# Retuning the prologue of the edge pipeline: how many first-turn groups read raw x rows, and how many steps overlap the node-table build

A Trainium2 kernel in raw Bass, reviewed for correctness before it was run.

## The reference

~~~python
import numpy as np
import jax
import jax.numpy as jnp
def _softmax(x, axis=-1):
    return jax.nn.softmax(x, axis=axis)
def _gelu(x):
    return jax.nn.gelu(x, approximate=True)
def _silu(x):
    return jax.nn.silu(x)
def _sigmoid(x):
    return jax.nn.sigmoid(x)
def _layernorm(x, axis=-1, eps=1e-05):
    m = jnp.mean(x, axis=axis, keepdims=True)
    v = jnp.var(x, axis=axis, keepdims=True)
    return (x - m) / jnp.sqrt(v + eps)
def _scatter_add(tgt, idx, src, axis=0):
    return tgt.at[idx].add(src)
def _segment_sum(src, seg, n):
    return jax.ops.segment_sum(src, seg, n)
kernel_name = 'mk_gnn_resnorm_d1_gnn_r8_602edb'
def setup_inputs(seed: int=0):
    np.random.seed(seed)
    _w = jnp.asarray
    def _rec_inputs():
        import jax
        import jax.numpy as jnp
        _gk = jax.random.key(seed)
        x = -0.0003713 + 1 * jax.random.normal(jax.random.fold_in(_gk, 1), (6250, 128), jnp.float32)
        _s = jax.random.randint(jax.random.fold_in(_gk, 2), (50000,), 0, 6250, jnp.int32)
        _d = jax.random.randint(jax.random.fold_in(_gk, 3), (50000,), 0, 6250, jnp.int32)
        _loop = jnp.arange(6250, dtype=jnp.int32)
        src = jnp.concatenate([_s, _d, _loop])
        dst = jnp.concatenate([_d, _s, _loop])
        _o = jnp.argsort(dst, stable=True)
        src = src[_o]
        dst = dst[_o]
        edge_attr_64 = 0.000102155 + 1.00015 * jax.random.normal(jax.random.fold_in(_gk, 11), (106250, 64), jnp.float32)
        edge_weight = jax.random.uniform(jax.random.fold_in(_gk, 13), (106250,), jnp.float32, 0.0, 0.999999)
        return (x, src, dst, edge_attr_64, edge_weight)
    x, src, dst, edge_attr_64, edge_weight = _rec_inputs()
    def _L0_gnn_setup():
        import jax, jax.numpy as jnp
        import numpy as np
        N_NODES = 12500
        N_EDGES = 62500
        IN_CH = 128
        EDGE_CH = 64
        def _glorot(key, shape):
            fan_in, fan_out = (shape[0], shape[1])
            lim = (6.0 / (fan_in + fan_out)) ** 0.5
            return jax.random.uniform(key, shape, jnp.float32, -lim, lim)
        key = jax.random.key(seed)
        ks = jax.random.split(key, 14)
        x = jax.random.normal(ks[0], (N_NODES, IN_CH), jnp.float32)
        edge_index = jax.random.randint(ks[1], (2, N_EDGES), 0, N_NODES, jnp.int64)
        edge_attr = jax.random.normal(ks[2], (N_EDGES, EDGE_CH), jnp.float32)
        timestamps = jax.random.uniform(ks[3], (N_EDGES,), jnp.float32)
        We1 = _glorot(ks[4], (EDGE_CH, 2 * EDGE_CH))
        be1 = jnp.zeros((2 * EDGE_CH,), jnp.float32)
        We2 = _glorot(ks[5], (2 * EDGE_CH, IN_CH))
        be2 = jnp.zeros((IN_CH,), jnp.float32)
        Wt = _glorot(ks[6], (1, IN_CH))
        bt = jnp.zeros((IN_CH,), jnp.float32)
        Wn1 = _glorot(ks[7], (2 * IN_CH, IN_CH))
        bn1 = jnp.zeros((IN_CH,), jnp.float32)
        Wn2 = _glorot(ks[8], (IN_CH, IN_CH))
        bn2 = jnp.zeros((IN_CH,), jnp.float32)
        return {'x': x, 'edge_index': edge_index, 'edge_attr': edge_attr, 'timestamps': timestamps, 'We1': We1, 'be1': be1, 'We2': We2, 'be2': be2, 'Wt': Wt, 'bt': bt, 'Wn1': Wn1, 'bn1': bn1, 'Wn2': Wn2, 'bn2': bn2}
    _L0_gnn_all = _L0_gnn_setup()
    _L0_gnn_in = {k: v for k, v in _L0_gnn_all.items() if k in ('We1', 'be1', 'We2', 'be2', 'Wt', 'bt', 'Wn1', 'bn1', 'Wn2', 'bn2')}
    del _L0_gnn_all
    return {'x': x, 'src': src, 'dst': dst, 'edge_attr_64': edge_attr_64, 'edge_weight': edge_weight, 'L0_gnn_We1': _L0_gnn_in['We1'], 'L0_gnn_be1': _L0_gnn_in['be1'], 'L0_gnn_We2': _L0_gnn_in['We2'], 'L0_gnn_be2': _L0_gnn_in['be2'], 'L0_gnn_Wt': _L0_gnn_in['Wt'], 'L0_gnn_bt': _L0_gnn_in['bt'], 'L0_gnn_Wn1': _L0_gnn_in['Wn1'], 'L0_gnn_bn1': _L0_gnn_in['bn1'], 'L0_gnn_Wn2': _L0_gnn_in['Wn2'], 'L0_gnn_bn2': _L0_gnn_in['bn2']}
def reference(x, src, dst, edge_attr_64, edge_weight, L0_gnn_We1, L0_gnn_be1, L0_gnn_We2, L0_gnn_be2, L0_gnn_Wt, L0_gnn_bt, L0_gnn_Wn1, L0_gnn_bn1, L0_gnn_Wn2, L0_gnn_bn2):
    import jax
    import jax.numpy as jnp
    def _L0_gnn_ref(x, edge_index, edge_attr, timestamps, We1, be1, We2, be2, Wt, bt, Wn1, bn1, Wn2, bn2):
        import jax, jax.numpy as jnp
        import numpy as np
        N_NODES = 12500
        N_EDGES = 62500
        IN_CH = 128
        EDGE_CH = 64
        def _glorot(key, shape):
            fan_in, fan_out = (shape[0], shape[1])
            lim = (6.0 / (fan_in + fan_out)) ** 0.5
            return jax.random.uniform(key, shape, jnp.float32, -lim, lim)
        ts = timestamps[:, None]
        ef = jax.nn.relu(edge_attr @ We1 + be1) @ We2 + be2
        tw = jax.nn.sigmoid(ts @ Wt + bt)
        ef = ef * tw
        row, col = (edge_index[0], edge_index[1])
        combined = jnp.concatenate([x[row], ef], axis=1)
        msg = jax.nn.relu(combined @ Wn1 + bn1) @ Wn2 + bn2
        out = jax.ops.segment_sum(msg, col, num_segments=x.shape[0])
        return out + x
    edge_index = jnp.stack([src, dst])
    x = _layernorm(x + _L0_gnn_ref(x, edge_index, edge_attr_64, edge_weight, L0_gnn_We1, L0_gnn_be1, L0_gnn_We2, L0_gnn_be2, L0_gnn_Wt, L0_gnn_bt, L0_gnn_Wn1, L0_gnn_bn1, L0_gnn_Wn2, L0_gnn_bn2), axis=-1)
    return x
_drawn_inputs = setup_inputs
def setup_inputs(seed=0):
    import zlib
    import numpy as np
    out = dict(_drawn_inputs(seed))
    spreads = {'L0_gnn_be1': (0.0, 0.1),
     'L0_gnn_be2': (0.0, 0.1),
     'L0_gnn_bt': (0.0, 0.678),
     'L0_gnn_bn1': (0.0, 0.1),
     'L0_gnn_bn2': (0.0, 0.1)}
    factors = {'edge_weight': 8.0, 'L0_gnn_Wt': 7.903}
    for name, (base, spread) in spreads.items():
        noise = np.random.default_rng([zlib.crc32(name.encode()), seed]).standard_normal(out[name].shape)
        drawn = base * np.exp(spread * noise) if base else spread * noise
        out[name] = jnp.asarray(drawn.astype(out[name].dtype))
    for name, factor in factors.items():
        out[name] = (out[name] * factor).astype(out[name].dtype)
    return out
~~~

## The kernel before

This version passed the check below.

~~~python
from contextlib import ExitStack
import concourse.bass as bass
from concourse import mybir
ALU = mybir.AluOpType
ACT = mybir.ActivationFunctionType
AX_X = mybir.AxisListType.X
F32 = mybir.dt.float32
BF16 = mybir.dt.bfloat16
I32 = mybir.dt.int32
DVE_ENGINE = mybir.EngineType.DVE
PE_ENGINE = mybir.EngineType.PE
P = 128
TILES = 4
GE = TILES * P
SG = 4
SE = SG * GE
W = 64
EPS = 1e-5
NT = 125
BT = 4
XCH = 10
PARTS = 3
ORDER = [0, 2, 1, 3]
def gnn_kernel(nc, x, src, dst, edge_attr, edge_weight, We1, be1, We2, be2, Wt, bt, Wn1, bn1, Wn2, bn2, out):
    N, C = x.shape
    E, F = edge_attr.shape
    SUPERS = 1 + E // SE
    G = SUPERS * SG
    SHARED = SUPERS * SE - E
    BODY = 2 * SG
    TURNS = SUPERS // 2
    RAW = BODY - 3
    EARLY = 2
    ROWS = [P, G - P]
    NTILES = N // NT
    BLOCKS = [(t, min(BT, NTILES - t)) for t in range(0, NTILES, BT)]
    CHUNKS = NTILES // XCH
    ZERO = -(-(N + W) // len(BLOCKS))
    assert C == P and F == 64 and E % SE and SUPERS % 2 == 0 and P < G <= 2 * P
    assert N % NT == 0 and NTILES % XCH == 0 and 0 < SHARED <= GE
    table = nc.dram_tensor("node_table", (N, C), F32).ap()
    t_parts = nc.dram_tensor("t_parts", (PARTS, G, GE), BF16).ap()
    spans_dram = nc.dram_tensor("spans_dram", (G, 2), I32).ap()
    with ExitStack() as ctx:
        def sb(name, shape, dt=F32):
            return ctx.enter_context(nc.sbuf_tensor(name, shape, dt))
        def psum(name, shape):
            return ctx.enter_context(nc.psum_tensor(name, shape, F32))
        def sem(name):
            return ctx.enter_context(nc.semaphore(name))
        ident = sb("ident", [P, P])
        ones_parts = sb("ones_parts", [PARTS, P], BF16)
        node_ids = sb("node_ids", [P, N + W])
        we1 = sb("we1", [P, C])
        we2 = sb("we2", [P, C])
        wn1 = sb("wn1", [P, 2, C])
        wn2 = sb("wn2", [P, C])
        be1_c, be2_c, wt_c, bt_c = (sb(n, [P, 1]) for n in ("be1_c", "be2_c", "wt_c", "bt_c"))
        bn1_all = sb("bn1_all", [P, C])
        bn2_all = sb("bn2_all", [P, C])
        x_sb = sb("x_sb", [NT, NTILES, C])
        table_sb = sb("table_sb", [NT, 3, BT, C])
        sums = sb("sums", [P, N + W])
        counts = sb("counts", [P, N + W])
        zero_c = sb("zero_c", [P, 1])
        stats = sb("stats", [NT, NTILES, 6])
        mean_var = sb("mean_var", [NT, NTILES, 2])
        std, rstd, shift = (sb(n, [NT, NTILES]) for n in ("std", "rstd", "shift"))
        eps_c = sb("eps_c", [P, 1])
        src_rows = sb("src_rows", [P, 2, GE], I32)
        dst_rows = sb("dst_rows", [P, 2, GE], I32)
        t_split = sb("t_split", [P, 2, PARTS, GE], BF16)
        span_f = sb("span_f", [P, 2, 2])
        span_i = sb("span_i", [P, 2, 2], I32)
        src_e = sb("src_e", [P, G + BODY, TILES])
        dst_e = sb("dst_e", [P, G, TILES])
        spans = sb("spans", [1, G, 2], I32)
        widths = sb("widths", [1, G])
        widest = sb("widest", [1, SUPERS], I32)
        ea = [sb(f"ea{i}", [P, SG, TILES * F]) for i in range(2)]
        tp = [sb(f"tp{i}", [PARTS, SG, GE], BF16) for i in range(2)]
        idx = [sb(f"idx{i}", [P, SG * TILES], I32) for i in range(2)]
        eaT = sb("eaT", [P, 2, 2, P])
        h1 = sb("h1", [P, 2, 2, GE // 2])
        tw = sb("tw", [P, 2, GE])
        efw = sb("efw", [P, 2, GE])
        gathered = sb("gathered", [P, BODY, GE])
        xgT = sb("xgT", [P, GE])
        pre = sb("pre", [P, 2, GE])
        h = sb("h", [P, BODY, GE])
        onehot = sb("onehot", [P, 2, TILES, W])
        onehot_more = sb("onehot_more", [P, TILES, W])
        hits = sb("hits", [P, 2, W])
        hits_more = sb("hits_more", [P, W])
        ids_f = h[:, 0:4, :].rearrange("p (a b) e -> p a b e", a=2)
        t_left = h[:, 4:6, :]
        t_rows = h[:, 6:8, :]
        xT = efw[:, :, :].rearrange("p b (t n) -> p b t n", t=BT)
        psT = psum("psT", [P, 2, P])
        psH = psum("psH", [P, 2, 512])
        psB = psum("psB", [P, GE])
        psE = psum("psE", [P, GE])
        psM = psum("psM", [P, GE])
        psA = psum("psA", [P, 512])
        psX = psum("psX", [P, 512])
        xT_banks, table_banks = [psX, psE], [psM, psA]
        y_banks = [psE, psM]
        wn1_in, weights_in, src_in, dst_in, t_in = (sem(n) for n in ("wn1_in", "weights_in", "src_in", "dst_in", "t_in"))
        x_in = [sem(f"x_in{i}") for i in range(CHUNKS)]
        table_out = [sem(f"table_out{i}") for i in range(3)]
        t_out, span_out, spans_in = sem("t_out"), sem("span_out"), sem("spans_in")
        edges_in = [sem(f"edges_in{i}") for i in range(2)]
        gather_in = [sem(f"gather_in{i}") for i in range(BODY)]
        y_out = sem("y_out")
        ident_ready, ones_ready, node_ids_ready, tables_zero = (
            sem(n) for n in ("ident_ready", "ones_ready", "node_ids_ready", "tables_zero"))
        xg_ps, xgT_ready = sem("xg_ps"), sem("xgT_ready")
        xT_ps, xT_ready, table_ps, table_ready = (sem(n) for n in ("xT_ps", "xT_ready", "table_ps", "table_ready"))
        src_cast, dst_cast, dst_masked = sem("src_cast"), sem("dst_cast"), sem("dst_masked")
        ids_ps, src_e_ready, dst_e_ready = sem("ids_ps"), sem("src_e_ready"), sem("dst_e_ready")
        split_step, span_found, span_ready, spans_ready = (
            sem(n) for n in ("split_step", "span_found", "span_ready", "spans_ready"))
        idx_ready = sem("idx_ready")
        eaT_ps, eaT_ready, h1_ps, h1_ready = (sem(n) for n in ("eaT_ps", "eaT_ready", "h1_ps", "h1_ready"))
        t_ps, tw_ready, ef_ps, efw_ready = (sem(n) for n in ("t_ps", "tw_ready", "ef_ps", "efw_ready"))
        msg_ps, pre_ready, h_ready = (sem(n) for n in ("msg_ps", "pre_ready", "h_ready"))
        onehot_ready, hits_ready, counts_added = (sem(n) for n in ("onehot_ready", "hits_ready", "counts_added"))
        sum_ps, sums_added = sem("sum_ps"), sem("sums_added")
        more_onehot, more_hits, more_counted, more_sum, more_added = (
            sem(n) for n in ("more_onehot", "more_hits", "more_counted", "more_sum", "more_added"))
        y_ps, y_ready, stats_ready, moments_ready = (sem(n) for n in ("y_ps", "y_ready", "stats_ready", "moments_ready"))
        std_ready, rstd_ready, shift_ready, y_done = (sem(n) for n in ("std_ready", "rstd_ready", "shift_ready", "y_done"))
        block = ctx.enter_context(nc.Block())
        x_tiles = x.rearrange("(t n) c -> n t c", n=NT)
        out_tiles = out.rearrange("(t n) c -> n t c", n=NT)
        table_tiles = table.rearrange("(t n) c -> n t c", n=NT)
        def wait(eng, semaphore, value):
            if not (isinstance(value, int) and value <= 0):
                eng.wait_ge(semaphore, value)
        def live(i, k, lag):
            return not isinstance(i, int) or (k >= lag if i == 0 else k < lag)
        def raw(i, g):
            return isinstance(i, int) and i == 0 and 0 <= g < RAW
        def main_loop(eng, step, depth):
            for k in range(EARLY, BODY):
                step(0, k)
            with eng.Fori(1, TURNS) as i:
                for k in range(BODY):
                    step(i, k)
            for k in range(depth):
                step(TURNS, k)
        def span_of(engine, g):
            return (nc.values_load(spans[0:1, bass.ds(g, 1), 0], engines=(engine,), min_val=0, max_val=N - 1),
                    nc.values_load(spans[0:1, bass.ds(g, 1), 1], engines=(engine,), min_val=0, max_val=N - 1))
        def least_of(engine, g):
            return nc.values_load(spans[0:1, bass.ds(g, 1), 0], engines=(engine,), min_val=0, max_val=N - 1)
        def by_group(a):
            return [a[E - SE:E].rearrange("(g e) -> g e", e=GE),
                    a[0:(P - SG) * GE].rearrange("(g e) -> g e", e=GE),
                    a[(P - SG) * GE:(G - SG) * GE].rearrange("(g e) -> g e", e=GE)]
        col, row = "(c a) -> c a", "(a c) -> a c"
        loads_first = [(wn1[:, :, :], Wn1.rearrange("(a k) c -> k a c", k=P)),
                       (bn1_all[:, :], bn1.rearrange(row, a=1).to_broadcast([P, C]))]
        loads_act = [(we1[0:F, :], We1), (we1[F:2 * F, :], We1), (be1_c[:, :], be1.rearrange(col, a=1)),
                     (we2[:, :], We2)]
        loads_sp = [(bt_c[:, :], bt.rearrange(col, a=1)), (wt_c[:, :], Wt.rearrange("a c -> c a")),
                    (be2_c[:, :], be2.rearrange(col, a=1)), (wn2[:, :], Wn2),
                    (bn2_all[:, :], bn2.rearrange(row, a=1).to_broadcast([P, C]))]
        N_WEIGHTS = len(loads_act) + len(loads_sp)
        @block.sync
        def _(sp):
            def load_x(c):
                sp.dma_start(x_sb[:, c * XCH:(c + 1) * XCH, :],
                             x_tiles[:, c * XCH:(c + 1) * XCH, :]).then_inc(x_in[c], 16)
            def load_rows(tile, a, landed, parts=(0, 1, 2)):
                last, first, second = by_group(a)
                places = [(tile[0:SG, 0, :], last), (tile[SG:P, 0, :], first), (tile[0:ROWS[1], 1, :], second)]
                for n in parts:
                    sp.dma_start(*places[n]).then_inc(landed, 16)
            load_rows(src_rows, src, src_in, (0, 1))
            load_x(0)
            load_rows(src_rows, src, src_in, (2,))
            load_rows(dst_rows, dst, dst_in)
            load_x(1)
            load_x(2)
            load_rows(t_rows, edge_weight, t_in)
            for c in range(3, CHUNKS):
                load_x(c)
            for to, of in loads_sp:
                sp.dma_start(to, of).then_inc(weights_in, 16)
            def load_edges(slot, start):
                sp.dma_start(ea[slot][:, :, :],
                             edge_attr[bass.ds(start, SE), :].rearrange("(g p j) f -> p g (j f)", p=P, j=TILES))\
                    .then_inc(edges_in[slot], 16)
            def load_t(m, slot):
                sp.dma_start(tp[slot][:, :, :], t_parts[:, bass.ds(m * SG, SG), :]).then_inc(edges_in[slot], 16)
            for b, (t0, n) in enumerate(BLOCKS):
                sp.wait_ge(table_ready, b + 1)
                sp.dma_start(table_tiles[:, t0:t0 + n, :], table_sb[:, b % 3, 0:n, :])\
                    .then_inc(table_out[b % 3], 16)
                if b == 1:
                    sp.wait_ge(span_ready, 2)
                    for r in range(2):
                        sp.dma_start(spans_dram[r * P:r * P + ROWS[r], :], span_i[0:ROWS[r], r, :])\
                            .then_inc(span_out, 16)
                if b == 4:
                    sp.wait_ge(span_out, 32)
                    sp.dma_start(spans[:, :, :], spans_dram.rearrange("(a g) k -> a g k", a=1)).then_inc(spans_in, 16)
                    load_edges(0, E - SE)
                if b == 5:
                    sp.wait_ge(split_step, 12)
                    for r in range(2):
                        sp.dma_start(t_parts[:, r * P:r * P + ROWS[r], :].rearrange("k g e -> g k e"),
                                     t_split[0:ROWS[r], r, :, :]).then_inc(t_out, 16)
                if b == 8:
                    sp.wait_ge(t_out, 32)
                    load_t(0, 0)
            load_edges(1, 0)
            load_t(1, 1)
            def load_super(m, slot, start):
                sp.wait_ge(eaT_ps, (m - 1) * SG)
                sp.wait_ge(t_ps, (m - 1) * SG)
                load_edges(slot, start)
                load_t(m, slot)
            with sp.Fori(1, TURNS) as i:
                load_super(i * 2, 0, i * (2 * SE) - SE)
                load_super(i * 2 + 1, 1, i * (2 * SE))
            for c in range(CHUNKS):
                sp.wait_ge(y_done, (c + 1) * XCH)
                sp.dma_start(out_tiles[:, c * XCH:(c + 1) * XCH, :],
                             x_sb[:, c * XCH:(c + 1) * XCH, :]).then_inc(y_out, 16)
            sp.wait_ge(y_out, 16 * CHUNKS)
        @block.gpsimd
        def _(pool):
            pool.memset(ident[:, :], 0.0).then_inc(ident_ready, 1)
            pool.wait_ge(ident_ready, 1)
            pool.affine_select(out=ident[:, :], in_=ident[:, :], compare_op=ALU.not_equal, fill=1.0,
                               base=0, pattern=[[-1, P]], channel_multiplier=1).then_inc(ident_ready, 1)
            pool.iota(node_ids[:, 0:P], pattern=[[1, P]], base=0, channel_multiplier=0,
                      allow_small_or_imprecise_dtypes=True).then_inc(node_ids_ready, 1)
            pool.memset(ones_parts[:, :], 1.0).then_inc(ones_ready, 1)
            pool.memset(eps_c[:, :], EPS).then_inc(ones_ready, 1)
            pool.memset(zero_c[:, :], 0.0).then_inc(ones_ready, 1)
            pool.memset(sums[:, :], 0.0).then_inc(tables_zero, 1)
            def gather_group(slot, q, rows):
                place = slot * SG + q
                for n in range(q * TILES, (q + 1) * TILES):
                    t = n - q * TILES
                    pool.indirect_dma_start(
                        gathered[:, place, t * C:(t + 1) * C], None, rows,
                        bass.IndirectOffsetOnAxis(idx[slot][:, n:n + 1], 0)).then_inc(gather_in[place], 16)
            for place in range(BODY):
                slot, q = place // SG, place % SG
                if q == 0:
                    pool.wait_ge(idx_ready, slot + 1)
                if place == RAW:
                    for r in range(3):
                        pool.wait_ge(table_out[r], 16 * len(BLOCKS[r::3]))
                gather_group(slot, q, x if place < RAW else table)
            with pool.Fori(1, TURNS) as i:
                for slot in range(2):
                    m = i * 2 + slot
                    pool.wait_ge(idx_ready, m + 1)
                    pool.nop(nofuse=True)
                    for q in range(SG):
                        pool.wait_ge(pre_ready, (m - 2) * SG + (q + 1))
                        pool.nop(nofuse=True)
                        gather_group(slot, q, table)
        @block.scalar
        def _(act):
            for to, of in loads_first:
                act.dma_start(to, of).then_inc(wn1_in, 16)
            for to, of in loads_act:
                act.dma_start(to, of).then_inc(weights_in, 16)
            act.wait_ge(ones_ready, 3)
            nc.scalar.activation(std[:, 0:1], zero_c[0:NT, :], ACT.Sigmoid)
            def zero_counts(b):
                at = slice(b * ZERO, min(N + W, (b + 1) * ZERO))
                nc.scalar.activation(counts[:, at], zero_c[:, :].to_broadcast([P, at.stop - at.start]), ACT.Copy)\
                    .then_inc(tables_zero, 1)
            def step(i, k):
                if live(i, k, 0) and not (isinstance(i, int) and i == TURNS):
                    g = i * BODY + k
                    act.wait_ge(eaT_ps, g + 1)
                    wait(act, h1_ps, g - 1)
                    nc.scalar.activation(eaT[:, k % 2, :, :], psT[:, :, :], ACT.Copy).then_inc(eaT_ready, 1)
                if live(i, k, 1):
                    g = i * BODY + (k - 1)
                    act.wait_ge(h1_ps, g + 1)
                    wait(act, ef_ps, g - 1)
                    nc.scalar.activation(h1[:, (k - 1) % 2, :, :], psH[:, :, 0:GE // 2], ACT.Relu,
                                         bias=be1_c[:, :]).then_inc(h1_ready, 1)
                    act.wait_ge(t_ps, g + 1)
                    wait(act, efw_ready, g - 1)
                    nc.scalar.activation(tw[:, (k - 1) % 2, :], psB[:, :], ACT.Sigmoid, bias=bt_c[:, :],
                                         scale=wt_c[:, :]).then_inc(tw_ready, 1)
                if raw(i, k - 2):
                    act.wait_ge(xg_ps, k - 1)
                    wait(act, msg_ps, k - 2)
                    nc.scalar.activation(xgT[:, :], psX[:, :], ACT.Copy).then_inc(xgT_ready, 1)
                if live(i, k, 3):
                    g = i * BODY + (k - 3)
                    act.wait_ge(pre_ready, g + 1)
                    if (k - 3) % SG == 0:
                        wait(act, sum_ps, g - SG)
                    nc.scalar.activation(h[:, (k - 3) % BODY, :], pre[:, (k - 3) % 2, :], ACT.Relu).then_inc(h_ready, 1)
            for b, (t0, n) in enumerate(BLOCKS):
                act.wait_ge(xT_ps, b + 1)
                if b >= 2:
                    act.wait_ge(table_ps, b - 1)
                nc.scalar.activation(xT[:, b % 2, 0:n, 0:NT],
                                     xT_banks[b % 2][:, :].rearrange("p (t n) -> p t n", t=BT)[:, 0:n, 0:NT],
                                     ACT.Copy).then_inc(xT_ready, 1)
                zero_counts(b)
                if b == len(BLOCKS) - 3:
                    act.wait_ge(weights_in, 16 * N_WEIGHTS)
                if b >= len(BLOCKS) - EARLY:
                    step(0, b - (len(BLOCKS) - EARLY))
            act.wait_ge(split_step, 12)
            act.wait_ge(ids_ps, 4)
            main_loop(act, step, 3)
            def normalize(b):
                t0, n = BLOCKS[b]
                act.wait_ge(shift_ready, b + 1)
                for t in range(t0, t0 + n):
                    nc.scalar.activation(x_sb[:, t, :], x_sb[:, t, :], ACT.Identity, bias=shift[:, t:t + 1],
                                         scale=rstd[:, t:t + 1]).then_inc(y_done, 1)
            act.wait_ge(ones_ready, 2)
            for b, (t0, n) in enumerate(BLOCKS):
                act.wait_ge(moments_ready, (t0 + n))
                nc.scalar.activation(std[:, t0:t0 + n], mean_var[:, t0:t0 + n, 1], ACT.Sqrt,
                                     bias=eps_c[0:NT, :]).then_inc(std_ready, 1)
                if b >= 1:
                    normalize(b - 1)
            normalize(len(BLOCKS) - 1)
        @block.tensor
        def _(pe):
            def transpose_ids(a, b):
                rows = ids_f[0:ROWS[b], a, b, :].rearrange("g (p j) -> g j p", j=TILES)
                for q, j in enumerate(ORDER):
                    mm = nc.tensor.transpose(psH[:, b, q * P:q * P + ROWS[b]], rows[:, j, :],
                                             ident[0:ROWS[b], 0:ROWS[b]])
                mm.then_inc(ids_ps, 1)
            pe.wait_ge(ident_ready, 2)
            for b in range(2):
                pe.wait_ge(src_cast, b + 1)
                transpose_ids(0, b)
            def transpose_x(b):
                t0, n = BLOCKS[b]
                for c in range(t0 // XCH, (t0 + n - 1) // XCH + 1):
                    pe.wait_ge(x_in[c], 16)
                if b >= 2:
                    pe.wait_ge(xT_ready, b - 1)
                for q in range(n):
                    mm = nc.tensor.transpose(xT_banks[b % 2][:, q * P:q * P + NT], x_sb[:, t0 + q, :],
                                             ident[0:NT, 0:NT])
                mm.then_inc(xT_ps, 1)
            def multiply_x(b):
                t0, n = BLOCKS[b]
                pe.wait_ge(xT_ready, b + 1)
                if b >= 2:
                    pe.wait_ge(table_ready, b - 1)
                for q in range(n):
                    mm = nc.tensor.matmul(table_banks[b % 2][0:NT, q * P:(q + 1) * P], xT[:, b % 2, q, 0:NT], wn1[:, 0, :],
                                          start=True, stop=True)
                mm.then_inc(table_ps, 1)
            windows = pe.alloc_register("pe_windows")
            pe.reg_mov(windows, 0)
            def more_windows(m, g, place):
                wide = nc.values_load(widest[0:1, bass.ds(m, 1)], engines=(PE_ENGINE,), min_val=0, max_val=N - 1)
                with pe.If(wide >= W):
                    wait(pe, sums_added, g)
                    for q in range(SG):
                        lo, hi = span_of(PE_ENGINE, m * SG + q)
                        with pe.If(hi - lo >= W):
                            with pe.Fori(lo + W, hi + 1, W):
                                pe.reg_add(windows, windows, 1)
                                n = pe.snap(windows, min_val=1)
                                pe.wait_ge(more_onehot, n)
                                for t in range(TILES):
                                    mm = nc.tensor.matmul(psA[:, 0:W], h[:, place + q, t * C:(t + 1) * C],
                                                          onehot_more[:, t, :], start=(t == 0), stop=(t == TILES - 1))
                                mm.then_inc(more_sum, 1)
                                pe.wait_ge(more_added, n)
            def step(i, k):
                if live(i, k, 0) and not (isinstance(i, int) and i == TURNS):
                    g = i * BODY + k
                    if k % SG == 0:
                        pe.wait_ge(edges_in[k // SG], i * 32 + 32)
                    wait(pe, eaT_ready, g)
                    for a in range(2):
                        mm = nc.tensor.transpose(psT[:, a, :], ea[k // SG][:, k % SG, a * P:(a + 1) * P], ident[:, :])
                    mm.then_inc(eaT_ps, 1)
                if live(i, k, 1):
                    g = i * BODY + (k - 1)
                    pe.wait_ge(eaT_ready, g + 1)
                    wait(pe, h1_ready, g)
                    for a in range(2):
                        mm = nc.tensor.matmul(psH[:, a, 0:GE // 2], we1[a * F:(a + 1) * F, :],
                                              eaT[a * F:(a + 1) * F, (k - 1) % 2, :, :], start=True, stop=True)
                    mm.then_inc(h1_ps, 1)
                    wait(pe, tw_ready, g)
                    nc.tensor.matmul(psB[:, :], ones_parts[:, :], tp[(k - 1) // SG % 2][:, (k - 1) % SG, :],
                                     start=True, stop=True).then_inc(t_ps, 1)
                if live(i, k, 2):
                    g = i * BODY + (k - 2)
                    pe.wait_ge(h1_ready, g + 1)
                    wait(pe, efw_ready, g)
                    nc.tensor.matmul(psE[:, :], we2[:, :], h1[:, (k - 2) % 2, :, :], start=True, stop=True)\
                        .then_inc(ef_ps, 1)
                if raw(i, k - 2):
                    place = k - 2
                    pe.wait_ge(gather_in[place], 16 * TILES)
                    wait(pe, xgT_ready, place)
                    for t in range(TILES):
                        mm = nc.tensor.transpose(psX[:, t * P:(t + 1) * P], gathered[:, place, t * C:(t + 1) * C],
                                                 ident[:, :])
                    mm.then_inc(xg_ps, 1)
                if live(i, k, 3):
                    g = i * BODY + (k - 3)
                    pe.wait_ge(efw_ready, g + 1)
                    wait(pe, pre_ready, g)
                    if raw(i, k - 3):
                        pe.wait_ge(xgT_ready, k - 2)
                    for t in range(TILES):
                        at = slice(t * P, (t + 1) * P)
                        mm = nc.tensor.matmul(psM[:, at], efw[:, (k - 3) % 2, at], wn1[:, 1, :],
                                              start=True, stop=not raw(i, k - 3))
                        if raw(i, k - 3):
                            mm = nc.tensor.matmul(psM[:, at], xgT[:, at], wn1[:, 0, :], start=False, stop=True)
                    mm.then_inc(msg_ps, 1)
                if live(i, k, 4):
                    g = i * BODY + (k - 4)
                    pe.wait_ge(h_ready, g + 1)
                    if k % SG == SG - 1:
                        more_windows(i * 2 + (k - 4) // SG, g, (k - 4) // SG % 2 * SG)
                    pe.wait_ge(onehot_ready, g + 1)
                    wait(pe, sums_added, g)
                    for t in range(TILES):
                        mm = nc.tensor.matmul(psA[:, 0:W], h[:, (k - 4) % BODY, t * C:(t + 1) * C],
                                              onehot[:, (k - 4) % 2, t, :], start=(t == 0), stop=(t == TILES - 1))
                    mm.then_inc(sum_ps, 1)
            transpose_x(0)
            pe.wait_ge(wn1_in, 32)
            for b in range(len(BLOCKS)):
                if b + 1 < len(BLOCKS):
                    transpose_x(b + 1)
                multiply_x(b)
                if b == 3:
                    pe.wait_ge(dst_masked, 1)
                    for r in range(2):
                        pe.wait_ge(src_e_ready, r + 1)
                        transpose_ids(1, r)
                if b == len(BLOCKS) - EARLY - 1:
                    pe.wait_ge(weights_in, 16 * N_WEIGHTS)
                    pe.wait_ge(dst_e_ready, 2)
                    pe.wait_ge(ones_ready, 1)
                if 0 <= b - (len(BLOCKS) - EARLY - 1) < EARLY:
                    step(0, b - (len(BLOCKS) - EARLY - 1))
            pe.wait_ge(xT_ready, len(BLOCKS))
            pe.wait_ge(table_ready, len(BLOCKS))
            pe.wait_ge(spans_ready, 2)
            main_loop(pe, step, 4)
            pe.wait_ge(sums_added, G)
            pe.wait_ge(counts_added, G)
            for b, (t0, n) in enumerate(BLOCKS):
                if b >= 2:
                    pe.wait_ge(y_ready, b - 1)
                for q in range(n):
                    at = slice((t0 + q) * NT, (t0 + q + 1) * NT)
                    rows = y_banks[b % 2][0:NT, q * P:(q + 1) * P]
                    nc.tensor.matmul(rows, sums[:, at], wn2[:, :], start=True, stop=False)
                    mm = nc.tensor.matmul(rows, counts[:, at], bn2_all[:, :], start=False, stop=True)
                mm.then_inc(y_ps, 1)
        @block.vector
        def _(dve):
            def cast(a, rows, b, done):
                nc.vector.tensor_copy(ids_f[0:ROWS[b], a, b, :], rows[0:ROWS[b], b, :]).then_inc(done, 1)
            def spread(ids, b, ready):
                nc.vector.tensor_copy(ids[:, b * P:b * P + ROWS[b], :].rearrange("p g q -> p q g"),
                                      psH[:, b, :].rearrange("p (q g) -> p q g", q=TILES)[:, :, 0:ROWS[b]])\
                    .then_inc(ready, 1)
            def stage_indices(m, slot):
                nc.vector.tensor_copy(idx[slot][:, :], src_e[:, bass.ds(m * SG, SG), :].rearrange("p g q -> p (g q)"))\
                    .then_inc(idx_ready, 1)
            nc.vector.memset(src_e[:, G:G + BODY, :], 0.0)
            dve.wait_ge(src_in, 48)
            for b in range(2):
                cast(0, src_rows, b, src_cast)
            dve.wait_ge(ids_ps, 1)
            spread(src_e, 0, src_e_ready)
            dve.wait_ge(src_e_ready, 1)
            stage_indices(0, 0)
            stage_indices(1, 1)
            dve.wait_ge(ids_ps, 2)
            spread(src_e, 1, src_e_ready)
            dve.wait_ge(dst_in, 48)
            for b in range(2):
                cast(1, dst_rows, b, dst_cast)
            dve.wait_ge(dst_cast, 2)
            def find_spans(b):
                for n, op in enumerate((ALU.min, ALU.max)):
                    nc.vector.tensor_reduce(span_f[0:ROWS[b], b, n:n + 1], ids_f[0:ROWS[b], 1, b, :], AX_X, op)\
                        .then_inc(span_found, 1)
            def split_t(s):
                b, part = s % 2, s // 2
                R = ROWS[b]
                left = t_left[0:R, b, :]
                if s >= 2:
                    dve.wait_ge(split_step, s - 1)
                if part == 0:
                    ins = nc.vector.tensor_copy(
                        left.rearrange("g (o i p) -> g o i p", o=2, i=2),
                        t_rows[0:R, b, :].rearrange("g (p i o) -> g o i p", i=2, o=2))
                elif part % 2:
                    ins = nc.vector.tensor_copy(t_split[0:R, b, part // 2, :], left)
                else:
                    ins = nc.vector.tensor_tensor(left, left, t_split[0:R, b, part // 2 - 1, :], ALU.subtract)
                ins.then_inc(split_step, 1)
            def double_ids(n):
                have = P << n
                more = min(have, N + W - have)
                if more > 0:
                    dve.wait_ge(node_ids_ready, 1 + n)
                    nc.vector.tensor_scalar(node_ids[:, have:have + more], node_ids[:, 0:more], float(have), None,
                                            ALU.add).then_inc(node_ids_ready, 1)
            dve.wait_ge(wn1_in, 32)
            for b, (t0, n) in enumerate(BLOCKS):
                dve.wait_ge(table_ps, b + 1)
                if b >= 3:
                    dve.wait_ge(table_out[b % 3], b // 3 * 16)
                nc.vector.tensor_tensor(table_sb[:, b % 3, 0:n, :],
                                        table_banks[b % 2][0:NT, 0:n * C].rearrange("p (t c) -> p t c", c=C),
                                        bn1_all[0:NT, :].rearrange("p (a c) -> p a c", a=1).to_broadcast([NT, n, C]),
                                        ALU.add).then_inc(table_ready, 1)
                if b == 0:
                    find_spans(0)
                if b == 1:
                    find_spans(1)
                    dve.wait_ge(span_found, 4)
                    for r in range(2):
                        nc.vector.tensor_copy(span_i[0:ROWS[r], r, :], span_f[0:ROWS[r], r, :]).then_inc(span_ready, 1)
                    nc.vector.memset(ids_f[0:1, 1, 0, 0:SHARED], -1.0).then_inc(dst_masked, 1)
                    dve.wait_ge(t_in, 48)
                if 2 <= b < 6:
                    for s in range((b - 2) * 3, (b - 1) * 3):
                        split_t(s)
                if b == 6:
                    for r in range(2):
                        dve.wait_ge(ids_ps, 3 + r)
                        spread(dst_e, r, dst_e_ready)
                if b == 7:
                    dve.wait_ge(spans_in, 16)
                    nc.vector.tensor_tensor(widths[:, :], spans[:, :, 1], spans[:, :, 0], ALU.subtract)\
                        .then_inc(spans_ready, 1)
                    dve.wait_ge(spans_ready, 1)
                    nc.vector.tensor_reduce(widest[:, :], widths[:, :].rearrange("a (m g) -> a m g", g=SG), AX_X,
                                            ALU.max).then_inc(spans_ready, 1)
                if b >= 6:
                    double_ids(b - 6)
            doublings = next(n for n in range(16) if P << n >= N + W)
            dve.wait_ge(node_ids_ready, 1 + doublings)
            dve.wait_ge(dst_e_ready, 2)
            dve.wait_ge(weights_in, 16 * N_WEIGHTS)
            dve.wait_ge(tables_zero, 1 + len(BLOCKS))
            dve.wait_ge(spans_ready, 2)
            windows = dve.alloc_register("dve_windows")
            dve.reg_mov(windows, 0)
            def find_hits(to, lo, g):
                return nc.vector.tensor_tensor(
                    to, node_ids[:, bass.ds(lo, W)].rearrange("p (a w) -> p a w", a=1).to_broadcast([P, TILES, W]),
                    dst_e[:, bass.ds(g, 1), :].rearrange("p a t -> p (a t)").rearrange("p (t a) -> p t a", a=1)
                    .to_broadcast([P, TILES, W]), ALU.is_equal)
            def add_tiles(to, hot):
                return nc.vector.tensor_reduce(to, hot.rearrange("p t w -> p w t"), AX_X, ALU.add)
            def add_at(to, lo, what):
                at = to[:, bass.ds(lo, W)]
                return nc.vector.tensor_tensor(at, at, what, ALU.add)
            def more_windows(m, g, counted):
                wide = nc.values_load(widest[0:1, bass.ds(m, 1)], engines=(DVE_ENGINE,), min_val=0, max_val=N - 1)
                with dve.If(wide >= W):
                    wait(dve, sums_added, g)
                    wait(dve, counts_added, counted)
                    for q in range(SG):
                        lo, hi = span_of(DVE_ENGINE, m * SG + q)
                        with dve.If(hi - lo >= W):
                            with dve.Fori(lo + W, hi + 1, W) as at:
                                dve.reg_add(windows, windows, 1)
                                n = dve.snap(windows, min_val=1)
                                find_hits(onehot_more[:, :, :], at, m * SG + q).then_inc(more_onehot, 1)
                                dve.wait_ge(more_onehot, n)
                                add_tiles(hits_more[:, :], onehot_more[:, :, :]).then_inc(more_hits, 1)
                                dve.wait_ge(more_hits, n)
                                add_at(counts, at, hits_more[:, :]).then_inc(more_counted, 1)
                                dve.wait_ge(more_sum, n)
                                add_at(sums, at, psA[:, 0:W]).then_inc(more_added, 1)
                                dve.wait_ge(more_counted, n)
                                dve.wait_ge(more_added, n)
            least = {}
            def step(i, k):
                if live(i, k, 3):
                    g = i * BODY + (k - 3)
                    least[(k - 3) % BODY] = lo = least_of(DVE_ENGINE, g)
                    wait(dve, sum_ps, g - 1)
                    find_hits(onehot[:, (k - 3) % 2, :, :], lo, g).then_inc(onehot_ready, 1)
                if live(i, k, 2):
                    g = i * BODY + (k - 2)
                    dve.wait_ge(ef_ps, g + 1)
                    dve.wait_ge(tw_ready, g + 1)
                    wait(dve, msg_ps, g - 1)
                    nc.vector.scalar_tensor_tensor(efw[:, (k - 2) % 2, :], psE[:, :], be2_c[:, :], tw[:, (k - 2) % 2, :],
                                                   ALU.add, ALU.mult).then_inc(efw_ready, 1)
                if live(i, k, 3):
                    g = i * BODY + (k - 3)
                    dve.wait_ge(onehot_ready, g + 1)
                    add_tiles(hits[:, (k - 3) % 2, :], onehot[:, (k - 3) % 2, :, :]).then_inc(hits_ready, 1)
                    dve.wait_ge(msg_ps, g + 1)
                    place = (k - 3) % BODY
                    dve.wait_ge(gather_in[place], (i if k < 3 else i + 1) * (16 * TILES))
                    wait(dve, h_ready, g - 1)
                    tiled = "p (t c) -> p t c"
                    if raw(i, k - 3):
                        rest = bn1_all[:, :].rearrange("p (a c) -> p a c", a=1).to_broadcast([P, TILES, C])
                    else:
                        rest = gathered[:, place, :].rearrange(tiled, c=C)
                    nc.vector.tensor_tensor(pre[:, (k - 3) % 2, :].rearrange(tiled, c=C),
                                            psM[:, :].rearrange(tiled, c=C), rest, ALU.add).then_inc(pre_ready, 1)
                    if place % SG == SG - 1 and not (isinstance(i, int) and i == TURNS):
                        stage_indices(i * 2 + (k - 3) // SG + 2, place // SG)
                    dve.wait_ge(hits_ready, g + 1)
                    wait(dve, counts_added, g)
                    add_at(counts, lo, hits[:, (k - 3) % 2, :]).then_inc(counts_added, 1)
                if live(i, k, 4):
                    g = i * BODY + (k - 4)
                    if k % SG == SG - 1:
                        last = isinstance(i, int) and i == TURNS
                        more_windows(i * 2 + (k - 4) // SG, g, G if last else g + 2)
                    lo = least_of(DVE_ENGINE, g) if k == 0 or (k - 4) % BODY not in least else least[(k - 4) % BODY]
                    dve.wait_ge(sum_ps, g + 1)
                    wait(dve, sums_added, g)
                    add_at(sums, lo, psA[:, 0:W]).then_inc(sums_added, 1)
            main_loop(dve, step, 4)
            def rescale(b):
                t0, n = BLOCKS[b]
                at = slice(t0, t0 + n)
                dve.wait_ge(std_ready, b + 1)
                nc.vector.reciprocal(rstd[:, at], std[:, at]).then_inc(rstd_ready, 1)
                dve.wait_ge(rstd_ready, b + 1)
                nc.vector.scalar_tensor_tensor(shift[:, at], mean_var[:, at, 0], -1.0, rstd[:, at], ALU.mult, ALU.mult)\
                    .then_inc(shift_ready, 1)
            for b, (t0, n) in enumerate(BLOCKS):
                rows = x_sb[:, t0:t0 + n, :]
                dve.wait_ge(y_ps, b + 1)
                nc.vector.scalar_tensor_tensor(rows, rows, 2.0,
                                               y_banks[b % 2][0:NT, 0:n * C].rearrange("p (t c) -> p t c", c=C),
                                               ALU.mult, ALU.add).then_inc(y_ready, 1)
                dve.wait_ge(y_ready, b + 1)
                for t in range(t0, t0 + n):
                    nc.vector.bn_stats(stats[:, t, :], x_sb[:, t, :]).then_inc(stats_ready, 1)
                for t in range(t0, t0 + n):
                    dve.wait_ge(stats_ready, t + 1)
                    nc.vector.bn_aggr(mean_var[:, t, :], stats[:, t, :]).then_inc(moments_ready, 1)
                if b >= 1:
                    rescale(b - 1)
            rescale(len(BLOCKS) - 1)
_INS = ['x', 'src', 'dst', 'edge_attr_64', 'edge_weight', 'L0_gnn_We1', 'L0_gnn_be1', 'L0_gnn_We2', 'L0_gnn_be2',
        'L0_gnn_Wt', 'L0_gnn_bt', 'L0_gnn_Wn1', 'L0_gnn_bn1', 'L0_gnn_Wn2', 'L0_gnn_bn2']
_OUT = ((6250, 128), 'float32')
def kernel(**inputs):
    import numpy as _np
    import concourse.bacc as _bacc
    from concourse import mybir as _mybir
    from concourse.bass_utils import run_bass_kernel_spmd as _run
    nc = _bacc.Bacc("TRN2", target_bir_lowering=False, num_devices=1)
    arrays, args = {}, []
    for name in _INS:
        a = _np.ascontiguousarray(inputs[name])
        arrays[f"in_{name}"] = a
        args.append(nc.dram_tensor(f"in_{name}", a.shape, _mybir.dt.from_np(a.dtype), kind="ExternalInput").ap())
    shape, dtype = _OUT
    args.append(nc.dram_tensor("out_y", shape, _mybir.dt.from_np(_np.dtype(dtype)), kind="ExternalOutput").ap())
    gnn_kernel(nc, *args)
    r = _run(nc, [arrays], core_ids=[0])
    return r.results[0]["out_y"]
~~~

## The change

The first groups of the edge pipeline gather rows of `x` and multiply them by `Wn1` on the TensorEngine, so they need not wait for the precomputed node table in DRAM. The change raises that set from five groups to six (`RAW = BODY - 2`), which gives the table's stores one more group of time to land. It also lowers from two to one the pipeline steps interleaved with the table build (`EARLY = 1`), leaving the last table blocks less disturbed.

~~~diff
--- before.py
+++ after.py
@@ -28,10 +28,10 @@
     G = SUPERS * SG
     SHARED = SUPERS * SE - E
     BODY = 2 * SG
     TURNS = SUPERS // 2
-    RAW = BODY - 3
-    EARLY = 2
+    RAW = BODY - 2
+    EARLY = 1
     ROWS = [P, G - P]
     NTILES = N // NT
     BLOCKS = [(t, min(BT, NTILES - t)) for t in range(0, NTILES, BT)]
     CHUNKS = NTILES // XCH
~~~

## The check

The check is the build for the chip, then a run in the instruction-level simulator with its race detector on. The run must end, and the outputs must be finite and agree with the reference within bounds. The ways it can end:

A. it passes
B. a data race: two accesses to the same memory (SBUF, PSUM or DRAM) that nothing orders, a PSUM bank conflict among them
C. a semaphore race: a wait that different increments can meet, or an increment or clear that is not ordered with a wait and can change what the wait sees
D. deadlock or hang: instructions wait on each other for ever, whether the build finds the cycle, the simulator stops, or the run times out
E. NaN or inf turns up in an output or on the way
F. wrong values: finite, but they differ from the reference by more than the check allows
G. a read of memory that was never written or still holds another tile's data, or an access out of bounds
H. the build refuses the kernel: no space, an operand or instruction that the hardware rules do not allow, or a check of the builder such as low-precision accumulation
I. the chip stops the program with an error

## The review, before the run

Sizes: E = 106250 and SE = 2048 give SUPERS = 52, G = 208, BODY = 8, TURNS = 26 and 13 blocks. `RAW` goes from 5 to 6 and `EARLY` from 2 to 1.

**EARLY.**
- PE now runs `step(0, 0)` after `multiply_x(11)`. ACT runs it at b = 12, after its own `xT_ready` increment.
- PE's `multiply_x(11)` needs `xT_ready` 12, which ACT gives at b = 11. `multiply_x(12)` needs 13, which ACT gives before it enters the step. There is no cycle.
- `main_loop` starts at `range(EARLY, BODY)`, so step 1 runs exactly once on PE and ACT. On DVE, `step(0, 1)` has nothing live.
- The waits on `weights_in`, `dst_e_ready` and `ones_ready` move to b = 11, still ahead of the edge pipeline's first use of `psH`, `we1` and `ones_parts`.
- ACT's waits `split_step` 12 and `ids_ps` 4 still precede any write of `h`, which aliases `ids_f`, `t_left` and `t_rows`.

**RAW, synchronisation.**
- Raw staging runs at `raw(i, k - 2)`, so k = 7 now stages place 5. PE waits `gather_in[5]` at 64 (four DMAs of 16) and `xgT_ready` at 5 before it overwrites `psX`.
- ACT waits `xg_ps` 6 and `msg_ps` 5 before it overwrites `xgT`. PE's read of `xgT` for group 4 is therefore over. PE can reach that `msg_ps` increment: its message block itself needs only `xgT_ready` 5, `efw_ready` 5 and `pre_ready` 4, and the waits ahead of it in that step ask for nothing that ACT gives later.
- The next gather into place 5 (m = 3, q = 1) waits `pre_ready` 6. That follows `msg_ps` 6, which follows PE's transposes of the place in program order. It is ordered.
- `psX` has no later user, and the extra `xgT_ready` increment satisfies no other wait.
- Pool's table wait moves from place 5 to place 6. Places 6 and 7 and all later gathers still follow it.

**RAW, what is computed.** This deserves the least trust. Three places must agree on which groups are raw.
- The gather decides by place: `gather_group(slot, q, x if place < RAW else table)`. Place 5 now receives raw `x[src]` rows.
- PE and DVE consume a group three steps late, under `raw(i, k - 3)`. In turn 0, k stops at 7, so this covers groups 0 to 4 only.
- Group 5 is consumed at k = 8, which is k = 0 of the `Fori` body with i = 1: g = 1·8 − 3 = 5 and place = (0 − 3) % 8 = 5.
- In that body `i` is a loop register, and `raw` requires `isinstance(i, int) and i == 0`. It returns False.

PE therefore issues only `efw @ wn1[:, 1, :]` with `stop=True`, and never multiplies `xgT` by `wn1[:, 0, :]`. The staged copy of place 5 is never read. DVE takes `rest = gathered[:, place, :].rearrange(tiled, c=C)` and adds it as if it were a table row.

Group 5's pre-activation becomes `ef·Wn1b + x[src]` where it should be `ef·Wn1b + x[src]·Wn1a + bn1`. The old `BODY - 3` was exactly the last value whose consumption fits in the unrolled turn.

**Size of the error.** Group 5 is the second group of super 1, which is edges 512 to 1023 in dst order. With about 17 edges per node that is about 30 nodes, near nodes 30 to 60. The entries of `x` have variance about 1, while `x·Wn1a` has about 128 · 0.0052 ≈ 0.67 and is essentially unrelated to `x`.

The message sum dominates `2x` in those rows, so after layernorm the error should be several tenths to above one on values of order one. All of it is finite. A bound on the whole-tensor norm would see a few percent, so only a very loose one could hide it.

**Other points.** Shapes, dtypes and operands are unchanged. Every byte read in `gathered` has been written by a complete gather.

Chances: A 0.04, B 0.02, C 0.01, D 0.02, E 0.005, F 0.89, G 0.005, H 0.005, I 0.005.

Forecast: F

## The result

The version gave wrong values.

~~~text
output 0 (6250, 128): relative error 3.025e-02 (under 2e-2 is asked for); farthest at (34, 109): 1.3963695764541626 for -0.32290640473365784
~~~

## Why

**The fault.** `RAW` is read by GpSimd's tests over places and by `raw`, a test over loop steps. The new value makes the two disagree for group 5.

GpSimd chooses the source by place: `gather_group(slot, q, x if place < RAW else table)`. With `RAW = BODY - 2 = 6`, place 5 receives rows of `x`. With the old value 5 it received rows of `table`, which hold `x·Wn1a + bn1`, where Wn1a is the half in `wn1[:, 0, :]`.

PE and DVE choose the arithmetic with `raw(i, k - 3)`, which asks for `isinstance(i, int) and i == 0`. `main_loop` calls `step(0, k)` only up to k = 7, so that test can name groups 0 to 4. Group 5 falls due at k = 8, which is k = 0 of the first trip of `eng.Fori(1, TURNS)`. There g = 1·8 − 3 = 5 and the place is (0 − 3) % 8 = 5, but `i` is a loop register and `raw` returns False.

**What then happens, in order.**
- At k = 7, `raw(0, 5)` holds for staging. PE transposes place 5 into `psX` and ACT copies it to `xgT`.
- In the first trip of the loop, PE issues only the `efw` matmul with `stop=not raw(i, k - 3)`, that is True. The product of `xgT` with `wn1[:, 0, :]` is never formed for this group.
- DVE takes `rest = gathered[:, place, :].rearrange(tiled, c=C)` and adds the raw `x` rows, as if they were table rows. Neither Wn1a nor `bn1` enters.

All waits are met and every byte is written, so nothing but the comparison can object.

**The message.** Super 0 is the tail `a[E - SE:E]`, so group 4 is edges 0 to 511 and group 5 is edges 512 to 1023. The edges are sorted by `dst`, and 106250 edges over 6250 nodes is 17 per node. Group 5 therefore covers roughly nodes 30 to 60, and the reported row 34 lies there. About 31 rows are 0.5 % of the output. If the relative error is a ratio of norms, 3.025e-2 over the whole tensor means about 0.43 per affected row, which fits a wrong term in one layer of the message. The values stay finite.

**What has nothing to do with it.** On PE and ACT, `EARLY = 1` moves step 1 from the table build into `main_loop`, and each step still runs once; on DVE `step(0, 1)` has nothing live. `RAW` alone accounts for the reported row.

**The repair.** None is shown. The smallest one is to restore `RAW = BODY - 3`, with `EARLY = 1` left as it is (not run). It would cure the fault: place 5 would again be gathered from `table`, which the loop body's arithmetic expects. Five is the largest value whose last group is consumed before the `Fori` begins. One way to allow a sixth raw group is to unroll the first trip of the loop as far as that group's consumption, with `raw` and `live`, which treat any other integer `i` as the drain, changed to accept it (not run).

**What is not settled.** The message names one element, so the extent of the wrong rows is counted from the code and not seen. The exact error measure is not shown. No run separates `RAW` from `EARLY`.

## On a chip

Yes. The emitted instructions themselves compute the wrong sum for group 5, so a chip would return the same finite wrong rows with no error. This rests on the code; no chip run is shown.

## The review in hindsight

The review named the cause and the letter. The deciding step was to follow the sixth raw group from its gather to its consumption: "Group 5 is consumed at k = 8, which is k = 0 of the `Fori` body with i = 1", where `raw` is False because `i` is a register. Its estimate of nodes 30 to 60 contains the reported row 34, and its "few percent" matches 3.025e-2.

One phrase overstates the margin: "only a very loose one could hide it". The bound was 2e-2, so the version failed by a factor of about 1.5, and a bound of 5e-2 on this measure would have let it through. The review had already counted about 30 wrong rows of 6250. The square root of that share is about 0.07, and a per-row error below one brings it close to an ordinary bound. The review's sentence on a loose check gave a few percent but did not set it against a bound of that size.

## What to carry to other kernels

When a software pipeline treats its first groups specially, check that the producer's test and the consumer's test name the same set. The consumer sits several steps later, so a constant may be valid at the gather and already out of range where the data is used. A predicate that tests for a Python integer, as `raw` does, is silently False inside a runtime loop whose `i` is a register, so with such a predicate and such a loop the last special group must be consumed in an unrolled step. A fault confined to one group of many can come close to a whole-tensor bound, so affected rows should be compared on their own.
